# A change to a kernel

A Trainium2 kernel in Tile. Each change is traced through the code before it is run; then its result is given, and at the end why.

## The inputs

From the reference program:

~~~python
kernel_name = 'mk_metaformer_d4_conv_nhwc96_8481a1'
~~~

The reference program's inputs, by name, type and shape:

~~~text
x: float32 [4, 64, 64, 96]
L0_conv_ln_gamma: float32 [96]
L0_conv_ln_beta: float32 [96]
L0_conv_W_in: float32 [96, 4896]
L0_conv_b_in: float32 [4896]
L0_conv_W_out: float32 [96, 96]
L0_conv_b_out: float32 [96]
L0_ffn_W1: float32 [384, 96]
L0_ffn_b1: float32 [384]
L0_ffn_W2: float32 [96, 384]
L0_ffn_b2: float32 [96]
L1_conv_in_proj_w: float32 [384, 96]
L1_conv_conv_w: float32 [192, 1, 3, 3]
L1_conv_conv_b: float32 [192]
L1_conv_x_proj_weight: float32 [4, 38, 192]
L1_conv_dt_projs_weight: float32 [4, 192, 6]
L1_conv_dt_projs_bias: float32 [4, 192]
L1_conv_A_logs: float32 [768, 16]
L1_conv_Ds: float32 [768]
L1_conv_out_norm_w: float32 [192]
L1_conv_out_norm_b: float32 [192]
L1_conv_out_proj_w: float32 [96, 192]
L1_ffn_W1: float32 [384, 96]
L1_ffn_b1: float32 [384]
L1_ffn_W2: float32 [96, 384]
L1_ffn_b2: float32 [96]
L2_conv_in_proj_w: float32 [384, 96]
L2_conv_conv_w: float32 [192, 1, 3, 3]
L2_conv_conv_b: float32 [192]
L2_conv_x_proj_weight: float32 [4, 38, 192]
L2_conv_dt_projs_weight: float32 [4, 192, 6]
L2_conv_dt_projs_bias: float32 [4, 192]
L2_conv_A_logs: float32 [768, 16]
L2_conv_Ds: float32 [768]
L2_conv_out_norm_w: float32 [192]
L2_conv_out_norm_b: float32 [192]
L2_conv_out_proj_w: float32 [96, 192]
L2_ffn_W1: float32 [384, 96]
L2_ffn_b1: float32 [384]
L2_ffn_W2: float32 [96, 384]
L2_ffn_b2: float32 [96]
L3_conv_in_proj_w: float32 [384, 96]
L3_conv_conv_w: float32 [192, 1, 3, 3]
L3_conv_conv_b: float32 [192]
L3_conv_x_proj_w: float32 [4, 38, 192]
L3_conv_dt_w: float32 [4, 192, 6]
L3_conv_dt_b: float32 [4, 192]
L3_conv_A_logs: float32 [768, 16]
L3_conv_Ds: float32 [768]
L3_conv_ln_g: float32 [192]
L3_conv_ln_b: float32 [192]
L3_conv_out_proj_w: float32 [96, 192]
L3_ffn_W1: float32 [384, 96]
L3_ffn_b1: float32 [384]
L3_ffn_W2: float32 [96, 384]
L3_ffn_b2: float32 [96]
~~~

## The kernel

This version passes the check below. Parts that the changes do not touch are left out, as marked.

~~~python
from contextlib import ExitStack
import numpy as np
import concourse.bass as bass
import concourse.tile as tile
from concourse import mybir
from concourse._compat import with_exitstack
from concourse.masks import make_identity
F32 = mybir.dt.float32
F16 = mybir.dt.float16
BF16 = mybir.dt.bfloat16
F8 = mybir.dt.float8e5
AF = mybir.ActivationFunctionType
ALU = mybir.AluOpType
NB = 4
HW = 64
L = HW * HW
C = 96
NS = 16
DI = 192
R = 6
HID = 4 * C
T = 1024
MM = 512
G = MM // 128
NSTRIP = L // MM
SR = MM // HW
NSEG = L // T
PAD = HW + 2
CHUNKS = (((0, 0), (64, 1)), ((64, 0), (0, 1)), ((128, 0), (128, 1)))
NB3 = 96
NC2 = 2 * NS
XPW = NB3 + 2 * R
W_IN = 0
W_OUT = W_IN + 6 * 128
W_CW = W_OUT + 2 * C
W_CB = W_CW + 9 + 6
W_DTB = W_CB + 2
W_AL = W_DTB + 6
W_DS = W_AL + 6 * NS
W_LN = W_DS + 6
W_XP = W_LN + 4
W_SSM = W_XP + 6 * XPW
LG, LQ = C // 32, NS // 4
LT = LG * LQ
L0_GATE = 2 * C
L0_OUT = L0_GATE + C
L0_BIAS = L0_OUT + C
L0_BO = L0_BIAS + 3 * LT + 2 + 3
L0_N = L0_BO + C
F_W2 = HID
F_B1 = F_W2 + 3 * C
F_B2 = F_B1 + 3
F_N = F_B2 + C
FILL = 1536
ON_POOL = (4, 12)
def columns(lhs, rhs, place):
    n = int(np.prod(rhs.shape[1:])) * (4 if rhs.dtype == F32 else 1)
    if place is None:
        return n
    rows, cols = lhs.shape[0], int(np.prod(lhs.shape[1:]))
    return n / (max(1, 128 // max(rows, 32)) * max(1, 128 // max(cols, 32)))
class InOrder:
    def __init__(self, tc, engine):
        self.tc, self.engine, self.last = tc, engine, None
        self.columns = 0
    def __getattr__(self, name):
        f = getattr(self.engine, name)
        def call(*a, **k):
            ins = f(*a, **k).ins
            if name == "matmul":
                self.columns += columns(a[1], a[2], k.get("tile_position"))
            elif name == "transpose":
                self.columns += columns(a[1], a[2], None)
            if self.last is not None:
                self.tc.add_manual_dep(
                    ins,
                    self.last,
                    mybir.DependencyInfo(mybir.DependencyClass.NoSync, mybir.DependencyReason.DATA),
                    reason="in order",
                )
            self.last = ins.name
        return call
class Chain:
    def __init__(self, gen, need=False):
        self.gen, self.need, self.done = gen, need, False
@with_exitstack
def metaformer(ctx: ExitStack, tc: tile.TileContext, x, l0_ab, l0_rest, ssm, ffn, out):
    nc = tc.nc
    pe, act, dve, pool, sp = (
        InOrder(tc, e) for e in (nc.tensor, nc.scalar, nc.vector, nc.gpsimd, nc.sync)
    )
    pools = {
        n: ctx.enter_context(tc.tile_pool(name=f"sb{n}", bufs=n)) for n in (1, 2, 3, 4, 5, 6, 13)
    }
    dram = ctx.enter_context(tc.tile_pool(name="dram", bufs=6, space=bass.MemoryType.DRAM))
    pbc = ctx.enter_context(tc.tile_pool(name="pbc", bufs=2, space=bass.MemoryType.PSUM))
    def sb(bufs, tag, shape, dtype=F32):
        return pools[bufs].tile(shape, dtype, tag=tag, name=tag)
    def const(name, shape, dtype=F32):
        return pools[1].tile(shape, dtype, name=name)
    wides = []
    def wide():
        return wides[0].tile([128, T], F32, tag="bc", name="bc")
    banks = {"free": 2, "back": 0, "pool": pbc}
    def bank(name):
        banks["free"] -= 1
        return banks["pool"].tile([128, MM], F32, tag="ps", name=name)
    def release():
        banks["back"] += 1
    def settle():
        banks["free"] += banks["back"]
        banks["back"] = 0
    def exp_and_ln():
        act.preload_act_table_set("natural_log_exp_and_others")
    def pump(chain):
        if chain is None or chain.done:
            return False
        if callable(chain.need):
            if not chain.need():
                return False
        elif chain.need and banks["free"] < 1:
            return False
        try:
            chain.need = next(chain.gen)
        except StopIteration:
            chain.done = True
        return True
    def drain(chain, others=lambda: None, until=lambda: False):
        while chain is not None and not chain.done and not until():
            if not pump(chain):
                others()
            settle()
    exp_and_ln()
    ident = const("ident", [128, 128])
    make_identity(nc, ident)
    twice = const("twice", [128, 128])
    for k in range(2):
        p = slice(64 * k, 64 * k + 64)
        dve.tensor_copy(twice[p, 0:64], ident[p, p])
        dve.tensor_copy(twice[p, 64:128], ident[p, p])
    stacked = twice[:, 0:64]
    mod32 = sb(3, "h", [NB3, 32])
    dve.tensor_tensor(mod32, ident[0:NB3, 0:32], ident[0:NB3, 32:64], ALU.add)
    dve.tensor_tensor(mod32, mod32, ident[0:NB3, 64:96], ALU.add)
    sel = const("sel", [NB3, NS, 128], BF16)
    for n in range(NS):
        for k in range(2):
            at = NS * k + n
            dve.tensor_copy(
                sel[:, n, 64 * k : 64 * k + 64], mod32[:, at : at + 1].to_broadcast([NB3, 64])
            )
    nothing = const("nothing", [NB3, 128], BF16)
    pool.memset(nothing, 0.0)
    fold = const("fold", [128, 32])
    dve.tensor_tensor(fold, ident[:, 0:32], ident[:, 32:64], ALU.add)
    dve.tensor_tensor(fold, fold, ident[:, 64:96], ALU.add)
    dve.tensor_tensor(fold, fold, ident[:, 96:128], ALU.add)
    ones = const("ones", [128, 1])
    pool.memset(ones, 1.0)
    minus = const("minus", [128, 1])
    pool.memset(minus, -1.0)
    small = {}
    for i, e in enumerate((1e-5, 1e-6)):
        small[e] = const(f"small{i}", [128, 1])
        pool.memset(small[e], e)
    ffw = []
    for layer in range(4):
        raw = sb(3, "da", [128, F_N])
        sp.dma_start(out=raw, in_=ffn[layer])
        w1 = const(f"w1_{layer}", [C, HID], F8)
        dve.tensor_copy(w1, raw[0:C, 0:HID], saturate=False)
        w2 = const(f"w2_{layer}", [128, 3, C], F8)
        dve.tensor_copy(w2, raw[:, F_W2:F_B1].rearrange("p (h c) -> p h c", h=3), saturate=False)
        b8 = sb(3, "h", [128, 3 + C], F8)
        dve.tensor_copy(b8, raw[:, F_B1:F_N], saturate=False)
        b = const(f"b_{layer}", [128, 3 + C])
        dve.tensor_copy(b, b8)
        ffw.append((w1, w2, b))
    class Norm:
        def __init__(self):
            t = sb(13, "norm", [128, 3, G])
            self.v, self.r, self.nm = (t[:, i, :] for i in range(3))
        def measure(self, src, width, e):
            st = sb(5, "st", [128, G, 6])
            mv = sb(5, "mv", [128, G, 2])
            for g in range(G):
                dve.bn_stats(st[:, g, :], src[:, g, 0:width])
                if g % 2:
                    yield
            for g in range(G):
                dve.bn_aggr(mv[:, g, :], st[:, g, :])
            yield
            act.activation(self.v, mv[:, :, 1], AF.Identity, bias=small[e])
            act.activation(self.nm, mv[:, :, 0], AF.Copy, scale=-1.0)
            act.activation(self.r, self.v, AF.Ln)
        def settle(self):
            act.activation(self.r, self.r, AF.Exp, scale=-0.5)
            yield
            refine(self.r, self.v)
            pool.tensor_tensor(self.nm, self.nm, self.r, ALU.mult)
    def refine(r, v):
        t = sb(5, "t", [128, G])
        pool.tensor_tensor(t, r, r, ALU.mult)
        pool.tensor_tensor(t, t, v, ALU.mult)
        pool.tensor_scalar(t, t, -0.5, 1.5, ALU.mult, ALU.add)
        pool.tensor_tensor(r, r, t, ALU.mult)
    def normalise(dst, src, width, r, nm):
        for g in range(G):
            act.activation(
                dst[:, g, 0:width],
                src[:, g, 0:width],
                AF.Identity,
                bias=nm[:, g : g + 1],
                scale=r[:, g : g + 1],
            )
    def transpose_strip(ps, src, lo, hi):
        for g in range(G):
            pe.transpose(ps[0 : hi - lo, 128 * g : 128 * g + 128], src[:, g, lo:hi], ident)
    def tokens(d, s):
        return d[s * MM : (s + 1) * MM, :].rearrange("(g p) c -> p g c", p=128)
    class Weights:
        def __init__(self, layer):
            self.layer, self.xp = layer, None
            self.w = sb(2, "w", [128, W_XP])
            sp.dma_start(out=self.w, in_=ssm[layer - 1, :, 0:W_XP])
        def derive(self):
            w = self.w
            self.decay = sb(2, "decay", [128, 6 * NS])
            act.activation(self.decay, w[:, W_AL:W_DS], AF.Exp)
            dve.tensor_scalar(self.decay, self.decay, -1.0, None, ALU.mult)
            skip = sb(2, "skip", [128, 3])
            dve.tensor_tensor(skip, w[:, W_DS : W_DS + 3], w[:, W_DS + 3 : W_DS + 6], ALU.add)
            self.skip = sb(2, "skipd", [128, 3, 64])
            for c in range(3):
                dve.tensor_scalar(self.skip[:, c, :], stacked, skip[:, c : c + 1], None, ALU.mult)
        def load_xp(self):
            if self.xp is None:
                self.xp = sb(1, "xp", [128, 6 * XPW])
                sp.dma_start(out=self.xp, in_=ssm[self.layer - 1, :, W_XP:W_SSM])
        def derive_taps(self, some):
            if 0 in some:
                self.lo = sb(1, "tap_lo", [128, 9, 128])
                self.hi = sb(1, "tap_hi", [128, 6, 128])
            for t in some:
                src, dst = (ident, self.lo[:, t, :]) if t < 9 else (twice, self.hi[:, t - 9, :])
                act.activation(dst, src, AF.Copy, scale=self.w[:, W_CW + t : W_CW + t + 1])
    weights = {}
    class Image:
        pass
    def join_orders(im, s, hold):
        yr, yc = hold["in"].pop(s)
        if s + 1 < NSTRIP:
            load_y(im, s + 1, hold)
        cols_a, part_c = hold["cols"]
        yt = sb(2, "yt", [128, G, DI])
        def join(ps, g):
# ... lines 257 to 264 left out
            for r in range(2):
                for k in range(2):
                    p = slice(64 * k, 64 * k + 64)
                    v = part_c.rearrange("p (c r) -> p r c", r=HW)[p, r0 + r, :]
                    q = 64 * r + 32 * k
                    pe.matmul(
                        hi[q : q + 32], v, ident[p, p], start=False, stop=True, tile_position=(64 * k, q)
                    )
        for pair in range(2):
# ... lines 274 to 277 left out
            yield
            act.copy(yt[:, 2 * pair : 2 * pair + 2, :], ps)
            release()
            yield pair == 0
# ... lines 282 to 285 left out
    def mixer_out(im, layer, s, hold):
# ... lines 287 to 295 left out
        for i, (a, b, z) in enumerate(((0, 128, zl), (128, 192, zh))):
# ... lines 297 to 308 left out
            for v, z, m in ((g[0], zl, 128), (g[1], zh, 64)):
                pool.tensor_tensor(v[0:m], v[0:m], z[0:m], ALU.mult)
                yield
        yield True
        ps = bank("out_proj")
        for q in range(G):
            t = slice(128 * q, 128 * q + 128)
            o = ps[:, C * q : C * q + C]
            pe.matmul(o, g[0][:, t], w[:, W_OUT : W_OUT + C], start=True, stop=False)
            pe.matmul(o, g[1][0:64, t], w[0:64, W_OUT + C : W_OUT + 2 * C], start=False, stop=True)
            yield
        yield
        x1 = sb(2, "x1", [128, G, C])
        dve.tensor_tensor(x1, xr, ps[:, 0 : G * C].rearrange("p (g c) -> p g c", g=G), ALU.add)
        release()
        yield
# ... lines 325 to 327 left out
    def load_x(im, s):
        xr = sb(2, "xr", [128, G, C])
        sp.dma_start(out=xr, in_=tokens(im.x, s))
        return xr
    def load_y(im, s, hold):
        t = slice(s * MM, (s + 1) * MM)
        yr, yc = sb(3, "pad0", [128, MM]), sb(3, "pad1", [64, MM])
        sp.dma_start(out=yc, in_=im.y[2, 0:64, t])
        sp.dma_start(out=yr[0:64], in_=im.y[0, 0:64, t])
        sp.dma_start(out=yr[64:128], in_=im.y[1, 0:64, t])
        hold["in"][s] = yr, yc
    def load_z(im, s):
        t = slice(s * MM, (s + 1) * MM)
        zl, zh = sb(2, "zl", [128, MM]), sb(2, "zh", [64, MM])
        sp.dma_start(out=zl, in_=im.z[0:128, t])
        sp.dma_start(out=zh, in_=im.z[128:DI, t])
        return zl, zh, load_x(im, s)
    def measure_x(im, s, hold):
        x1 = load_x(im, s)
        yield
        yield
        norm = Norm()
        yield from norm.measure(x1, C, 1e-5)
        hold["x", s] = x1, norm
    def feed_forward(im, layer, s, hold, dst):
        w1, w2, b = ffw[layer]
        x1, norm = hold.pop(("x", s))
        yield from norm.settle()
        yield
        xh = sb(1, "xh", [128, G, C])
        normalise(xh, x1, C, norm.r, norm.nm)
        yield
        yield True
        ps = bank("ff_xt")
        transpose_strip(ps, xh, 0, C)
        yield
        yield
        yield
        xq = sb(1, "xq", [C, MM], F8)
        dve.tensor_copy(xq, ps[0:C], saturate=False)
        release()
        yield True
        hq = sb(1, "hq", [128, 3, MM], F8)
        late = None
        for i in range(3):
            ps = bank("ff_h")
            pe.matmul(ps, w1[:, 128 * i : 128 * i + 128], xq, start=True, stop=True)
            if late is not None:
                pool.tensor_copy(hq[:, i - 1, :], late, saturate=False)
            yield
            h = sb(2, "ff_h", [128, MM], F16)
            act.copy(h, ps)
            release()
            late = sb(2, "ff_h2", [128, MM], F16)
            act.activation(late, h, AF.Relu, bias=b[:, i : i + 1])
            yield i < 2
        pool.tensor_copy(hq[:, 2, :], late, saturate=False)
        yield
        yield True
        ps = bank("ff_y")
        for g in range(G):
            for i in range(3):
                pe.matmul(
                    ps[:, C * g : C * g + C],
                    hq[:, i, 128 * g : 128 * g + 128],
                    w2[:, i, :],
                    start=i == 0,
                    stop=i == 2,
                )
            if g % 2:
                yield
        y = sb(1, "ff_y", [128, G, C], F16)
        act.copy(y, ps[:, 0 : G * C].rearrange("p (g c) -> p g c", g=G))
        release()
        yield
        pool.tensor_tensor(y, y, b[:, None, 3 : 3 + C].to_broadcast([128, G, C]), ALU.add)
        yield
        x2 = sb(1, "xh", [128, G, C])
        pool.tensor_tensor(x2, x1, y, ALU.add)
        yield
        yield
        sp.dma_start(out=tokens(dst, s), in_=x2)
        if layer < 3:
            yield
            norm = hold["norm", s] = Norm()
            yield from norm.measure(x2, C, 1e-6)
    def normalise_in(im, s, hold):
# ... lines 415 to 423 left out
        ps = bank("in_xt")
        transpose_strip(ps, xh, 0, C)
        yield
        hold["xt"] = sb(1, "hq", [C, MM])
        act.copy(hold["xt"], ps[0:C])
        release()
    def project_in(im, layer, s, hold):
        w, xt = weights[layer].w, hold["xt"]
        pads = [sb(3, f"pad{i}", [128, SR + 2, PAD]) for i in range(2)]
        before = hold["pads"].get(s - 1)
        for i, p in enumerate(pads):
            pool.memset(p[:, :, 0:1], 0.0)
            pool.memset(p[:, :, PAD - 1 : PAD], 0.0)
            m = 128 if i == 0 else 64
            if s == 0:
                pool.memset(p[0:m, 0, :], 0.0)
            if s == NSTRIP - 1:
                pool.memset(p[0:m, SR + 1, :], 0.0)
        hold["pads"][s] = pads
        inner = slice(1, 1 + HW)
        for i, p in enumerate(pads):
            yield True
            ps = bank("in_proj")
            pe.matmul(ps, w[0:C, W_IN + 128 * i : W_IN + 128 * i + 128], xt, start=True, stop=True)
            yield
            v = ps.rearrange("p (h w) -> p h w", w=HW)
            m = 128 if i == 0 else 64
            act.copy(p[0:m, 1 : 1 + SR, inner], v[0:m])
            if i == 1:
                act.copy(p[64:128, 0:SR, inner], v[64:128])
            if before is not None:
                act.copy(before[i][0:m, SR + 1, inner], v[0:m, 0, :])
                act.copy(p[0:m, 0, inner], before[i][0:m, SR, inner])
            release()
        zs = []
        for i, m in ((0, 128), (1, 64)):
            yield True
            o = W_IN + 256 + 128 * i
            ps = bank("z")
            pe.matmul(ps[0:m], w[0:C, o : o + m], xt, start=True, stop=True)
            yield
            z = sb(2, "zl" if i == 0 else "zh", [m, MM])
            act.copy(z, ps[0:m])
            release()
            zs.append(z)
        hold["z"][s] = zs
    def take_in(im, layer, s, hold):
        yield from normalise_in(im, s, hold)
        yield
        yield from project_in(im, layer, s, hold)
    def gate_z(im, s, hold):
        if s < NSTRIP:
            for z in hold["z"][s]:
                act.activation(z, z, AF.Silu)
    def store_z(im, s, hold):
        if s < NSTRIP:
            t = slice(s * MM, (s + 1) * MM)
            for z, a in zip(hold["z"].pop(s), (0, 128)):
                sp.dma_start(out=im.z[a : a + z.shape[0], t], in_=z)
    def convolve(im, layer, s, hold):
# ... lines 484 to 492 left out
        for i, group in enumerate(groups):
            ps = bank("conv")
            for at, (lhs, rhs) in enumerate(group):
                pe.matmul(ps, lhs, rhs, start=at == 0, stop=at == len(group) - 1)
                yield
            v = sb(1, f"u{i}", [128, MM])
            act.copy(v, ps)
            release()
            yield i == 0
            raw.append(v)
        for i, v in enumerate(raw):
            act.activation(v, v, AF.Silu, bias=w[:, W_CB + i : W_CB + i + 1])
        gate_z(im, s + 1, hold)
        exp_and_ln()
        yield
        yield
        store_z(im, s + 1, hold)
        t = slice(s * MM, (s + 1) * MM)
        cols_a, part_c = hold["cols"]
        sp.dma_start(out=im.u[0, 0:64, t], in_=raw[0][0:64])
        sp.dma_start(out=im.u[1, 0:64, t], in_=raw[0][64:128])
        sp.dma_start(out=im.u[2, 0:64, t], in_=raw[1][0:64])
        for p, src, dst, c0, nc_ in (
            (slice(0, 128), raw[0], cols_a, 0, HW),
            (slice(0, 64), raw[1], part_c, 0, HW // 2),
            (slice(64, 128), raw[1], part_c, HW // 2, HW // 2),
        ):
            pool.tensor_copy(
                dst[p].rearrange("p (c r) -> p r c", r=HW)[:, SR * s : SR * s + SR, :],
                src[p].rearrange("p (r c) -> p r c", c=HW)[:, :, c0 : c0 + nc_],
            )
            if p.start or p.stop == 128:
                yield
        if s == NSTRIP - 1:
            yield
            sp.dma_start(out=im.u[1, 64:128, :], in_=cols_a[0:64])
            sp.dma_start(out=im.u[0, 64:128, :], in_=cols_a[64:128])
            for k in range(2):
                sp.dma_start(
                    out=im.u[2, 64:128, k * L // 2 : (k + 1) * L // 2],
                    in_=part_c[64 * k : 64 * k + 64],
                )
    def between(im, layer, dst=None):
        hold = {"in": {}, "pads": {}, "z": {}}
        new = dram.tile([L, C], F32, tag="x", name="x") if dst is None else dst
        def columns():
            return sb(1, "cols_a", [128, L]), sb(1, "part_c", [128, L // 2])
        def first():
            if layer:
                cols_a, part_c = hold["cols"] = columns()
                sp.dma_start(out=cols_a[0:64], in_=im.y[1, 64:128, :])
                sp.dma_start(out=cols_a[64:128], in_=im.y[0, 64:128, :])
                for k in range(2):
                    sp.dma_start(
                        out=part_c[64 * k : 64 * k + 64],
                        in_=im.y[2, 64:128, k * L // 2 : (k + 1) * L // 2],
                    )
                load_y(im, 0, hold)
            for _ in range(9 if layer else 3):
                yield
        yield [Chain(first())]
        done = {"y": 0, "x": 0, "end": 0}
        def joins():
            for s in range(NSTRIP):
                yield lambda: done["x"] > s - 2
                yield True
                yield from join_orders(im, s, hold)
                done["y"] += 1
        def mixers():
            for s in range(NSTRIP):
                yield lambda: done["end"] > s - 2 and (layer == 0 or done["y"] > s)
                if layer:
                    yield from mixer_out(im, layer, s, hold)
                else:
                    yield from measure_x(im, s, hold)
                done["x"] += 1
        def feeds():
            for s in range(NSTRIP):
                yield lambda: done["x"] > s
                yield from feed_forward(im, layer, s, hold, new)
                done["end"] += 1
        yield [Chain(f()) for f in (feeds, mixers, joins)[: 3 if layer else 2]]
        if dst is not None:
            return
        def second():
            if layer + 1 not in weights:
                weights[layer + 1] = Weights(layer + 1)
                for _ in range(4):
# ... lines 581 to 586 left out
            im.u = dram.tile([3, 128, L], F32, tag="u", name="u")
            im.z = dram.tile([DI, L], F32, tag="z", name="z")
            hold["cols"] = columns()
            hold["in"][0] = load_x(im, 0)
            yield
            yield
        yield [Chain(second())]
        done = {"in": 0, "out": 0}
        def takes():
            for s in range(NSTRIP):
                yield lambda: done["out"] > s - 3
                yield from take_in(im, layer + 1, s, hold)
                done["in"] += 1
        def convolves():
            yield lambda: done["in"] > 0
            gate_z(im, 0, hold)
            exp_and_ln()
            yield
            yield
            store_z(im, 0, hold)
            for s in range(NSTRIP):
                yield lambda: done["in"] > min(s + 1, NSTRIP - 1)
                yield True
                yield from convolve(im, layer + 1, s, hold)
                done["out"] += 1
        yield [Chain(f()) for f in (convolves, takes)]
    class Job:
        def __init__(self, rounds, rate=1.4):
            self.rounds, self.rate, self.credit = rounds, rate, 0.0
            self.chains, self.done = [], False
        def step(self):
            self.credit = min(self.credit + self.rate, 3.0)
            while self.credit >= 1 and not self.done:
                self.credit -= 1
                while not self.done and all(c.done for c in self.chains):
                    self.chains = next(self.rounds, None)
                    self.done = self.chains is None
                if self.done:
                    break
                for c in self.chains:
                    pump(c)
        def finish(self):
            while not self.done:
                self.step()
                settle()
    class Item:
        def __init__(self, im, layer, d, seg, chunk):
            self.im, self.layer, self.d, self.seg, self.chunk = im, layer, d, seg, chunk
            self.first, self.last = (seg == 0, seg == NSEG - 1) if d == 0 else (seg == NSEG - 1, seg == 0)
    class Segment:
        pass
    def load_segment(item):
        sg = Segment()
        t = slice(item.seg * T, (item.seg + 1) * T)
        sg.steps = False
        sg.us = [sb(4, "u", [128, T]) for _ in range(3)]
        for c in range(3):
            sp.dma_start(out=sg.us[c], in_=item.im.u[c, :, t])
        weights[item.layer].load_xp()
        sg.bs = sb(2, "bs", [NB3, T], BF16)
        sg.cs = dram.tile([2 * NC2, T], F32, tag="cs", name="cs")
        return sg
    def prepare_segment(item, sg):
        xp = weights[item.layer].xp
        rows = sg.rows = sb(1, "rows", [128, T])
        for k in range(2):
            cols = slice(k * MM, (k + 1) * MM)
            ps = bank("x_proj")
            for c in range(3):
                o = (3 * item.d + c) * XPW
                pe.matmul(
                    ps[0:XPW], xp[:, o : o + XPW], sg.us[c][:, cols], start=c == 0, stop=c == 2
                )
                if c:
                    yield
            bs = sg.bs[:, cols]
            act.copy(rows[0:XPW, cols], ps[0:XPW])
            sg.steps = k == 1
            act.copy(bs[0:32], ps[0:32])
            yield
            rem = rows[64:96, cols]
            dve.tensor_tensor(rem, ps[0:32], bs[0:32], ALU.subtract)
            release()
            yield
            for p in (32, 64):
                act.copy(bs[p : p + 32], rem)
            yield k == 0
        sp.dma_start(out=sg.cs, in_=rows[0 : 2 * NC2])
        pool.tensor_tensor(sg.bs[64:96], rows[64:96], sg.bs[64:96], ALU.subtract)
    def prepare_chunk(item):
        w, sg = weights[item.layer].w, item.sg
        i = 3 * item.d + item.chunk
        bias = w[:, W_DTB + i : W_DTB + i + 1]
        f = w[NB3 : NB3 + 2 * R, W_IN + 128 * i : W_IN + 128 * (i + 1)]
        delta, du = sb(2, "delta", [128, T]), sb(2, "du", [128, T])
        for k in range(2):
            cols = slice(k * MM, (k + 1) * MM)
            ps = bank("dt_proj")
            pe.matmul(ps, f, sg.rows[NB3 : NB3 + 2 * R, cols], start=True, stop=True)
            yield
            act.activation(delta[:, cols], ps, AF.Identity, bias=bias)
            release()
            yield k == 0
        act.activation(delta, delta, AF.Softplus)
        exp_and_ln()
        yield
        yield
        pool.tensor_tensor(du, delta, sg.us[item.chunk], ALU.mult)
        item.delta, item.du = delta, du
    def next_segment(items):
        sg = load_segment(items[0])
        for i in items:
            i.sg = sg
        yield
        yield
        yield True
        yield from prepare_segment(items[0], sg)
    def scans(stages, jobs, pac):
        items = [
            Item(im, layer, d, seg if d == 0 else NSEG - 1 - seg, chunk)
            for im, layer in stages
            for d in range(2)
            for seg in range(NSEG)
            for chunk in range(3)
        ]
        at = lambda q: items[q] if 0 <= q < len(items) else None
        sg = load_segment(items[0])
        for i in items[:3]:
            i.sg = sg
        drain(Chain(prepare_segment(items[0], sg), True))
        drain(Chain(prepare_chunk(items[0]), True))
        tiles = [(i, n) for i in items for n in range(NS)]
        last = len(tiles) - 1
        live = {}
        carries = {}
        per = 2 * NSEG * 3
        def start(i):
            if i.first:
                carries[i.chunk] = sb(2, f"carry{i.chunk}", [128, NS])
                pool.memset(carries[i.chunk], 0.0)
            i.carry = carries[i.chunk]
        def on_pool(k):
            return 0 <= k <= last and tiles[k][1] in ON_POOL
        def rows_of(i, first, dst):
            for half in range(2):
                row = first + NS * half
                sp.dma_start(
                    out=dst[64 * half : 64 * half + 64],
                    in_=i.sg.cs[row : row + 1, :].to_broadcast([64, T]),
                )
        def c_rows(k):
            i, n = tiles[k]
            c = live[k, "c"] = sb(6, "c", [128, T])
            rows_of(i, NC2 + n, c)
        def b_from_dram(k):
            i, n = tiles[k]
            b = live[k, "b"] = sb(1, "e", [128, T])
            rows_of(i, n, b)
        def times_b_on_pool(k):
            i, n = tiles[k]
            b = live[k, "b"]
            pool.tensor_tensor(b, i.du, b, ALU.mult)
        def decays(k):
            i, n = tiles[k]
            da = live[k, "da"] = wide() if on_pool(k) else sb(3, "da", [128, T])
            at = (3 * i.d + i.chunk) * NS + n
            act.activation(da, i.delta, AF.Exp, scale=weights[i.layer].decay[:, at : at + 1])
        def b_rows(k):
            i, n = tiles[k]
            b = live[k, "b"] = wide()
            for half in range(2):
                cols = slice(half * MM, (half + 1) * MM)
                pe.matmul(
                    b[:, cols], sel[:, n, :], i.sg.bs[:, cols], start=True, stop=True
                )
        def scan(k, beside):
            i, n = tiles[k]
            da, b = live.pop((k, "da")), live.pop((k, "b"))
            if not on_pool(k):
                dve.tensor_tensor(b, i.du, b, ALU.mult)
            beside()
            h = live[k, "h"] = sb(3, "h", [128, T])
            step = slice(None, None, -1 if i.d else 1)
            dve.tensor_tensor_scan(
                h[:, step],
                da[:, step],
                b[:, step],
                initial=i.carry[:, n : n + 1],
                op0=ALU.mult,
                op1=ALU.add,
            )
        def carry(k):
            i, n = tiles[k]
            if not i.last:
                end = 0 if i.d else T - 1
                act.copy(i.carry[:, n : n + 1], live[k, "h"][:, end : end + 1])
        def times_c(k):
            i, n = tiles[k]
            c = live[k, "c"]
            pool.tensor_tensor(c, live.pop((k, "h")), c, ALU.mult)
        def add_quarters(i, v, lhs, start, stop):
            for k in range(2):
                for j in range(2):
                    p = slice(64 * j, 64 * j + 64)
                    o = 64 * (j ^ k)
                    pe.matmul(
                        i.acc[o : o + 64, j * MM : (j + 1) * MM],
                        lhs[p],
                        v[p, k * MM : (k + 1) * MM],
                        start=start,
                        stop=stop,
                        tile_position=(64 * j, o),
                    )
        def accumulate(k):
            i, n = tiles[k]
            h = live.pop((k, "c"))
            if n == 0:
                i.acc = pac.tile([128, T], F32, tag="acc", name="acc")
                if i.d == 0:
                    add_quarters(i, i.sg.us[i.chunk], weights[i.layer].skip[:, i.chunk, :], True, False)
                else:
                    add_quarters(i, i.yf, stacked, True, False)
            add_quarters(i, h, stacked, False, n == NS - 1)
        def keep_busy(i, n):
            for j in range(n):
                pe.matmul(
                    i.acc[:, j % 2 * MM : (j % 2 + 1) * MM],
                    nothing,
                    sel[:, 0 : MM // 128, :],
                    start=False,
                    stop=False,
                )
        def take(i):
            i.y = sb(2, "y", [128, T])
            act.copy(i.y, i.acc)
        def store(i):
            for j in range(2):
                for k in range(2):
                    o = 64 * (j ^ k)
                    t = i.seg * T + k * MM
                    sp.dma_start(
                        out=i.im.y[i.chunk, 64 * j : 64 * j + 64, t : t + MM],
                        in_=i.y[o : o + 64, j * MM : (j + 1) * MM],
                    )
        chain = segment = None
        start(items[0])
        c_rows(0)
        c_rows(1)
        decays(0)
        decays(1)
        b_rows(0)
        b_from_dram(ON_POOL[0])
        working = []
        def work():
            while working and working[0].done:
                working.pop(0)
            if working:
                working[0].step()
        for k in range(last + 5):
            q, n = divmod(k, NS)
            if k <= last:
                item = items[q]
                nxt = at(q + 1)
                if n == 0:
                    if q % per == 0:
                        item.im.y = dram.tile([3, 128, L], F32, tag="y", name="y")
                        working += jobs[q // per]
                    if item.chunk == 2:
                        drain(segment, work, lambda: nxt.sg.steps)
                    chain = Chain(prepare_chunk(nxt), True) if nxt is not None else None
                if item.chunk == 1 and n == 4 and at(q + 2) is not None:
                    if q % per == per - 2:
                        for job in jobs[q // per][:1]:
                            while not job.done:
                                work()
                                settle()
                    segment = Chain(next_segment(items[q + 2 : q + 5]))
                if n == 8 and nxt is not None:
                    start(nxt)
                if n == 8 and nxt is not None and nxt.d == 1:
                    nxt.yf = sb(2, "y", [128, T])
                    sp.dma_start(out=nxt.yf, in_=nxt.im.y[nxt.chunk, :, nxt.seg * T : (nxt.seg + 1) * T])
            def beside():
                pump(chain)
                pump(segment)
                if n == 13:
                    drain(chain, work)
                    if item.chunk == 2:
                        drain(segment, work)
                work()
            full = items[(k - 4) // NS] if k >= 4 and (k - 4) % NS == NS - 1 else None
            if full is not None:
                take(full)
            if 0 <= k - 1 <= last:
                carry(k - 1)
            if on_pool(k + 1):
                decays(k + 1)
            if k + 2 <= last:
                c_rows(k + 2)
                if not on_pool(k + 2):
                    decays(k + 2)
            if on_pool(k + 5):
                b_from_dram(k + 5)
            if k + 1 <= last and not on_pool(k + 1):
                b_rows(k + 1)
            if 0 <= k - 1 <= last:
                times_c(k - 1)
            if on_pool(k + 2):
                times_b_on_pool(k + 2)
            before = pe.columns - (2 * MM if on_pool(k + 1) else 0)
            if k <= last:
                scan(k, beside)
            if full is not None:
                store(full)
            if 0 <= k - 3 <= last:
                fill = max(0, FILL - int(pe.columns - before)) // MM
                if tiles[k - 3][1] == NS - 1:
                    keep_busy(tiles[k - 3][0], fill)
                accumulate(k - 3)
                if tiles[k - 3][1] < NS - 1:
                    keep_busy(tiles[k - 3][0], fill)
            settle()
        while working:
            work()
            settle()
    def gated(images, job, pac):
        blocks = [sb(4, "u", [128, T]) for _ in range(4)] + [sb(2, "w", [128, T])]
        for i, v in enumerate(blocks):
            n = min(T, 3 * LT * 128 - i * T)
            sp.dma_start(out=v[0:C, 0:n], in_=l0_ab[:, i * T : i * T + n])
        rest = sb(1, "e", [128, T])
        sp.dma_start(out=rest[0:C, 0:L0_BIAS], in_=l0_rest[0:C, 0:L0_BIAS])
        bias = const("l0_bias", [128, L0_N - L0_BIAS])
        sp.dma_start(out=bias, in_=l0_rest[:, L0_BIAS:L0_N])
        def block(kind, i):
            b = kind * LT + i
            return blocks[b // 8][0:C, b % 8 * 128 : b % 8 * 128 + 128]
        def col(i):
            return bias[:, i : i + 1]
        b_out = bias[:, L0_BO - L0_BIAS : L0_N - L0_BIAS]
        class Strip:
            pass
        def load(im, s):
            st = Strip()
            st.im, st.s = im, s
            st.xr = sb(2, "x1", [128, G, C])
            sp.dma_start(out=st.xr, in_=tokens(im.src, s))
            return st
        def prepare(st):
            norm, again = Norm(), Norm()
# ... lines 937 to 941 left out
            pool.tensor_scalar(var, norm.v, -1e-6, None, ALU.add)
            pool.tensor_tensor(var, var, norm.r, ALU.mult)
            pool.tensor_tensor(var, var, norm.r, ALU.mult)
            pool.tensor_scalar(var, var, 1e-3, None, ALU.add)
            yield
# ... lines 947 to 949 left out
            refine(again.r, again.v)
            pool.tensor_tensor(norm.r, norm.r, again.r, ALU.mult)
            pool.tensor_tensor(norm.nm, norm.nm, again.r, ALU.mult)
            yield
            xh = sb(2, "bs", [128, G, C])
            normalise(xh, st.xr, C, norm.r, norm.nm)
            yield True
# ... lines 957 to 959 left out
            at = 3 * LT + 2
            rows = sb(1, ("rows", "xp")[st.s % 2], [C, 2, MM])
            st.xn, st.gate = rows[:, 0, :], rows[:, 1, :]
            act.activation(
                st.xn, ps[0:C], AF.Identity, bias=col(at + 2)[0:C], scale=col(at + 1)[0:C]
# ... lines 965 to 967 left out
            ps = bank("l0_gate")
            pe.matmul(ps[0:C], rest[0:C, L0_GATE : L0_GATE + C], st.xn, start=True, stop=True)
            yield
            act.activation(st.gate, ps[0:C], AF.Sigmoid, bias=col(at)[0:C])
# ... lines 972 to 977 left out
            for kind in range(2):
                yield True
                ps = bank("l0_dv")
                o = kind * C
                pe.matmul(ps[0:C], rest[0:C, o : o + C], st.xn, start=True, stop=True)
                yield
                b = col(3 * LT + kind)[0:C]
                if kind == 0:
                    act.activation(one[0:C, 0:MM], ps[0:C], AF.Identity, bias=b)
                else:
                    dve.scalar_tensor_tensor(
                        one[0:C, MM:T], ps[0:C], b, one[0:C, 0:MM], ALU.add, ALU.mult
                    )
                release()
            yield
            for dst, cols in ((st.delta, slice(0, MM)), (st.du, slice(MM, T))):
                for g in range(LG):
                    for q in range(4):
# ... lines 996 to 1023 left out
        acc = pac.tile([128, MM], F32, tag="sum", name="sum")
# ... lines 1025 to 1028 left out
        def project(t):
            st, i = t["st"], t["i"]
            t["ab"] = wide()
            for kind in range(2):
                pe.matmul(
                    t["ab"][:, kind * MM : (kind + 1) * MM], block(kind, i), st.xn, start=True, stop=True
                )
        def recur(t):
            st, i, ab = t["st"], t["i"], t["ab"]
            g = i // LQ
            da = sb(3, "da", [128, T])[:, 0:MM]
            dve.scalar_tensor_tensor(da, ab[:, 0:MM], col(i), st.delta[g], ALU.add, ALU.mult)
            db = ab[:, MM:T]
            dve.scalar_tensor_tensor(db, db, col(LT + i), st.du[g], ALU.add, ALU.mult)
            h = t["h"] = sb(3, "h", [128, T])[:, 0:MM]
            dve.tensor_tensor_scan(
                h, da, db, initial=st.carry[:, i : i + 1], op0=ALU.mult, op1=ALU.add
            )
        def project_c(t):
            t["c"] = pac.tile([128, MM], F32, tag="c", name="c")
            pe.matmul(t["c"], block(2, t["i"]), t["st"].xn, start=True, stop=True)
        def times_c(t):
            st, i, h = t["st"], t["i"], t["h"]
            act.copy(st.carry[:, i : i + 1], h[:, MM - 1 : MM])
            c = sb(6, "c", [128, T])[:, 0:MM]
            act.activation(c, t["c"], AF.Identity, bias=col(2 * LT + i))
            pool.tensor_tensor(c, h, c, ALU.mult)
            t["h"] = c
        def accumulate(three):
            for t in three:
                g, q = divmod(t["i"], LQ)
                pe.matmul(
                    acc[32 * g : 32 * g + 32],
                    fold,
                    t["h"],
                    start=q == 0,
                    stop=q == LQ - 1,
                    tile_position=(0, 32 * g),
                )
        order = [LQ * g + q for q in range(LQ) for g in range(LG)]
        tiles = [(im, s, i) for im, s in strips for i in order]
        made = {}
        current, coming, carry = None, st, None
        def make(k):
# ... lines 1073 to 1076 left out
            if i == 0:
                drain(ahead, help_job)
                current = coming
                if s == 0:
                    carry = sb(2, "l0_carry", [128, LT])
                    pool.memset(carry, 0.0)
                    im.x = dram.tile([L, C], F32, tag="x", name="x")
# ... lines 1084 to 1090 left out
        def help_job():
            if job is not None and not job.done:
                job.step()
# ... lines 1094 to 1120 left out
    with tc.tile_pool(name="pbig", bufs=2, space=bass.MemoryType.PSUM) as wides_pool:
        wides.append(wides_pool)
        with tc.tile_pool(name="pl0", bufs=1, space=bass.MemoryType.PSUM) as pl0:
# ... lines 1124 to 1126 left out
        for at in range(len(stages)):
# ... lines 1128 to 1133 left out
        with tc.tile_pool(name="pac", bufs=1, space=bass.MemoryType.PSUM) as pac:
            scans(stages, jobs, pac)
    with tc.tile_pool(name="pend", bufs=6, space=bass.MemoryType.PSUM) as pend:
        banks.update(free=6, back=0, pool=pend)
# ... lines 1138 to 1140 left out
    def tiles(v):
        v = v.reshape(*v.shape[:-2], LG, 32, LQ, 4)
        n = v.ndim
        v = v.transpose(*range(n - 4), n - 4, n - 2, n - 1, n - 3)
        return v.reshape(*v.shape[:-4], LT, 128)
# ... lines 1146 to 1157 left out
def _chunks(v):
    v = v.reshape(2, 2, DI, -1)
    v = [np.concatenate([v[:, o, c : c + 64] for c, o in halves], 1) for halves in CHUNKS]
    return np.stack(v, 1).transpose(2, 0, 1, 3)
# ... lines 1162 to 1166 left out
        for chunk, halves in enumerate(CHUNKS):
# ... lines 1168 to 1178 left out
        for chunk, halves in enumerate(CHUNKS):
# ... lines 1180 to 1196 left out
def _ffn(W1, b1, W2, b2):
    w = np.zeros((128, F_N), np.float32)
    w[:C, :HID] = W1.T
    w[:, F_W2:F_B1] = W2.T.reshape(3, 128, C).transpose(1, 0, 2).reshape(128, -1)
    w[:, F_B1:F_B2] = b1.reshape(3, 128).T
    w[:, F_B2:F_N] = b2
    return w
# ... lines 1204 to 1211 left out
def kernel(**inputs):
# ... lines 1213 to 1228 left out
    args = [nc.dram_tensor(n, a.shape, mybir.dt.from_np(a.dtype), kind="ExternalInput").ap() for n, a in arrays.items()]
    args.append(nc.dram_tensor("out_0", (NB * L, C), F32, kind="ExternalOutput").ap())
# ... lines 1231 to 1235 left out
~~~

## The check

Each version is built for the chip and then run in the instruction-level simulator with its race detector on. The run must end, and the outputs must be finite and agree with the reference within bounds. A version can fail by a data race, a semaphore race, a deadlock, NaN or inf, wrong values, a read of memory that it has not written, or a refusal by the build. The simulator fills memory that was never written with NaN and refuses most reads of bytes that still belong to an earlier tile. Tile gives a tile its slot at its first write; tiles of one tag take their slots in the order in which the code first writes them, while other ready work may be reordered; a deadlock over slots is found when the kernel is built. The race detector takes semaphore waits and drains, with what follows from them, as order. Queue order serves between TensorE's matmuls and transposes, except in the row-tile case below; on another engine it does not order a compute instruction's write after an earlier compute instruction's read, whatever the distance. It also counts as data races, when nothing orders them, two engines on one PSUM bank and 32-partition quadrant, reads included; two matmuls from different row tiles of one tiling mode into one bank and quadrant; and two Pool instructions in which different Q7 cores both read or both write the same 16 partitions, the cores being counted from each operand's start partition. A wait on an engine's compute instruction covers its earlier compute instructions. Most reads of SBUF or PSUM bytes last written under another tensor's name are refused, padding included.

## Change 1, to the kernel above

~~~diff
--- before.py
+++ after.py
@@ -52,7 +52,7 @@
 F_B2 = F_B1 + 3
 F_N = F_B2 + C
 FILL = 1536
-ON_POOL = (4, 12)
+ON_POOL = (4, 9, 15)
 def columns(lhs, rhs, place):
     n = int(np.prod(rhs.shape[1:])) * (4 if rhs.dtype == F32 else 1)
     if place is None:
@@ -149,6 +149,9 @@
             dve.tensor_copy(
                 sel[:, n, 64 * k : 64 * k + 64], mod32[:, at : at + 1].to_broadcast([NB3, 64])
             )
+    less = const("less", [64, 32], BF16)
+    for p in (0, 32):
+        dve.tensor_scalar(less[p : p + 32], ident[p : p + 32, p : p + 32], -1.0, None, ALU.mult)
     nothing = const("nothing", [NB3, 128], BF16)
     pool.memset(nothing, 0.0)
     fold = const("fold", [128, 32])
@@ -373,7 +376,7 @@
             ps = bank("ff_h")
             pe.matmul(ps, w1[:, 128 * i : 128 * i + 128], xq, start=True, stop=True)
             if late is not None:
-                pool.tensor_copy(hq[:, i - 1, :], late, saturate=False)
+                act.copy(hq[:, i - 1, :], late, saturate=False)
             yield
             h = sb(2, "ff_h", [128, MM], F16)
             act.copy(h, ps)
@@ -381,7 +384,7 @@
             late = sb(2, "ff_h2", [128, MM], F16)
             act.activation(late, h, AF.Relu, bias=b[:, i : i + 1])
             yield i < 2
-        pool.tensor_copy(hq[:, 2, :], late, saturate=False)
+        act.copy(hq[:, 2, :], late, saturate=False)
         yield
         yield True
         ps = bank("ff_y")
@@ -517,7 +520,7 @@
             (slice(0, 64), raw[1], part_c, 0, HW // 2),
             (slice(64, 128), raw[1], part_c, HW // 2, HW // 2),
         ):
-            pool.tensor_copy(
+            act.copy(
                 dst[p].rearrange("p (c r) -> p r c", r=HW)[:, SR * s : SR * s + SR, :],
                 src[p].rearrange("p (r c) -> p r c", c=HW)[:, :, c0 : c0 + nc_],
             )
@@ -664,15 +667,20 @@
             sg.steps = k == 1
             act.copy(bs[0:32], ps[0:32])
             yield
-            rem = rows[64:96, cols]
-            dve.tensor_tensor(rem, ps[0:32], bs[0:32], ALU.subtract)
+            for parts in (1, 2):
+                pe.matmul(ps[0:32], ident[0:32, 0:32], rows[0:32, cols], start=True, stop=False)
+                for i in range(parts):
+                    p = slice(32 * i, 32 * i + 32)
+                    pe.matmul(
+                        ps[0:32], less[p], bs[p], start=False, stop=i == parts - 1, tile_position=(32 * i, 0)
+                    )
+                yield
+                act.copy(bs[32 * parts : 32 * parts + 32], ps[0:32])
+                if parts == 1:
+                    yield
             release()
-            yield
-            for p in (32, 64):
-                act.copy(bs[p : p + 32], rem)
             yield k == 0
         sp.dma_start(out=sg.cs, in_=rows[0 : 2 * NC2])
-        pool.tensor_tensor(sg.bs[64:96], rows[64:96], sg.bs[64:96], ALU.subtract)
     def prepare_chunk(item):
         w, sg = weights[item.layer].w, item.sg
         i = 3 * item.d + item.chunk
@@ -689,6 +697,9 @@
             yield k == 0
         act.activation(delta, delta, AF.Softplus)
         exp_and_ln()
+        yield
+        yield
+        yield
         yield
         yield
         pool.tensor_tensor(du, delta, sg.us[item.chunk], ALU.mult)
@@ -725,6 +736,8 @@
                 carries[i.chunk] = sb(2, f"carry{i.chunk}", [128, NS])
                 pool.memset(carries[i.chunk], 0.0)
             i.carry = carries[i.chunk]
+        def ready(i):
+            return lambda: i.sg.steps and banks["free"] > 0
         def on_pool(k):
             return 0 <= k <= last and tiles[k][1] in ON_POOL
         def rows_of(i, first, dst):
@@ -835,7 +848,6 @@
         decays(0)
         decays(1)
         b_rows(0)
-        b_from_dram(ON_POOL[0])
         working = []
         def work():
             while working and working[0].done:
@@ -851,9 +863,7 @@
                     if q % per == 0:
                         item.im.y = dram.tile([3, 128, L], F32, tag="y", name="y")
                         working += jobs[q // per]
-                    if item.chunk == 2:
-                        drain(segment, work, lambda: nxt.sg.steps)
-                    chain = Chain(prepare_chunk(nxt), True) if nxt is not None else None
+                    chain = Chain(prepare_chunk(nxt), ready(nxt)) if nxt is not None else None
                 if item.chunk == 1 and n == 4 and at(q + 2) is not None:
                     if q % per == per - 2:
                         for job in jobs[q // per][:1]:
@@ -870,9 +880,9 @@
                 pump(chain)
                 pump(segment)
                 if n == 13:
-                    drain(chain, work)
                     if item.chunk == 2:
                         drain(segment, work)
+                    drain(chain, work)
                 work()
             full = items[(k - 4) // NS] if k >= 4 and (k - 4) % NS == NS - 1 else None
             if full is not None:
@@ -885,8 +895,8 @@
                 c_rows(k + 2)
                 if not on_pool(k + 2):
                     decays(k + 2)
-            if on_pool(k + 5):
-                b_from_dram(k + 5)
+            if on_pool(k + 4):
+                b_from_dram(k + 4)
             if k + 1 <= last and not on_pool(k + 1):
                 b_rows(k + 1)
             if 0 <= k - 1 <= last:
~~~

### Trace

1. The hunks, in order.
- `ON_POOL = (4, 9, 15)`: changes which tiles take `b` from tag "e" (SBUF, 1 slot) and `da` from tag "bc" (PSUM, 2 slots).
- `less`: new const [64, 32] BF16, two DVE writes from `ident`.
- `hq[:, i - 1, :]` and `hq[:, 2, :]`: the F16 to F8 copies move from Pool to ACT.
- `convolve`: the strided copies into `cols_a` and `part_c` move from Pool to ACT.
- `prepare_segment`: the split of `bs` moves to matmuls into `ps[0:32]` of bank "x_proj". `rem` and the Pool subtract go.
- `prepare_chunk`: three more yields before the write of `du`.
- `ready(i)`: new Python predicate.
- The prologue call `b_from_dram(ON_POOL[0])` is removed.
- The drain at n == 0 is replaced by `ready(nxt)`.
- At n == 13 the segment is drained before the chunk.
- `b_from_dram` leads by 4 trips instead of 5.

2. Tag "e". For a Pool tile K the load is at trip K-4, `times_b_on_pool` at K-2 and the scan at K. The Pool tiles are 4, 9, 15, 20, 25, 31, and so on, with loads at trips 0, 5, 11, 16, 21, 27. Is the single slot free at each load? The load for 9 is at trip 5, after scan 4. The load for 15 is at trip 11, after scan 9. The load for 20 is at trip 16, after scan 15. The smallest gap between Pool tiles is 5, one more than the lead, so no load is written ahead of its predecessor's last reader. Trip 0 has `on_pool(4)` true, which replaces the removed prologue call. Every load falls within its own item (n = 0, 5, 11), whose `sg.cs` store was written earlier.

3. Tag "bc". At trip k, `decays(k + 1)` takes `wide()` if k+1 is a Pool tile; otherwise `b_rows(k + 1)` takes it. That is one wide tile per k, with tiles k and k+1 live, which fills two slots. Tile n = 15 gets its `da` at n = 14 from its own `i.delta`. The next item's `delta` is first read by `decays(k + 2)` at n = 14, after `drain(chain, work)` at n = 13.

4. `less`. `less[0:32]` is `-ident[0:32, 0:32]` and `less[32:64]` is `-ident[32:64, 32:64]`. Input and output start on the same partition, all 64 rows are written before `scans`, and -1 and 0 are exact in BF16. The growth is 64 bytes a partition, so no space sum is formed.

5. The copies moved to ACT. `late` is written by `act.activation(late, h, AF.Relu, ...)` before each copy reads it. Tag "ff_h2" has 2 slots, and the copy of `late` i-1 is written before `late` i is first written. In `convolve` source and destination share the partition range `p` and the later dims stay inside the row. Whether `act.copy` takes `saturate=False` with an F8 output the Trainium skill does not say. This is an open chance of a build refusal, with no printed line to support it.

6. Values in `prepare_segment`, k = 0. `rows[0:108]` receives `ps[0:108]`, and `bs[0:32]` receives hi, the BF16 rounding of x.
- parts = 1: the identity matmul with `start=True` writes x to `ps[0:32]`, and `less[0:32]` adds -hi. `bs[32:64]` receives mid, the rounding of x - hi.
- parts = 2: x is written again, then -hi and -mid are added. `bs[64:96]` receives the rest.
`sel` sums rows r, r+32 and r+64 through `mod32`, which gives hi + mid + lo as before. Each `start=True` clears the written-bits of quadrant 0 only, and partitions 32 to 107 were already copied to `rows`. All 96 rows of `bs` are written for both halves. `rows[64:96]` keeps the x_proj values, and only `rows[0:64]` and `rows[96:108]` are read afterwards. The removed DVE subtract and Pool subtract guarded only `rem`, which is gone. The arithmetic is sound if the matmuls are ordered.

7. Order between ACT and PE on bank "x_proj". ACT reads `ps`, PE rewrites `ps[0:32]`, ACT reads it again. These are accesses of two engines to one tile, for which Tile places semaphores. The parts = 2 identity matmul overwrites what `act.copy(bs[32:64], ps[0:32])` read, so it waits on that copy, and the same wait covers the write of `bs[32:64]`.

8. Order between the PE instructions of parts = 2. The loop issues three in a row:
- `ident[0:32, 0:32]` by `rows[0:32]` into `ps[0:32]`;
- i = 0: `less[0:32]`, `bs[0:32]`, `tile_position=(0, 0)`, into `ps[0:32]`;
- i = 1: `less[32:64]`, `bs[32:64]`, `tile_position=(32, 0)`, into `ps[0:32]`.
The last two are both 32 by 32 tiles, so they share a tiling mode. Their row tiles are 0 and 32. Both write the same bank, quadrant 0, columns 0 to 511. Does anything order them beyond the queue? `InOrder` adds only `DependencyClass.NoSync` edges. Tile gives two TensorE instructions queue order alone. The one semaphore the i = 1 matmul could need is on ACT's write of `bs[32:64]`, which step 7 shows already met, and it says nothing of the i = 0 matmul finishing. The Trainium skill, "PSUM — Partial Sum Buffer", states that different row tiles cannot access one bank at once, that software must synchronise them, and that two such writes into one bank and quadrant raise a collision or give wrong sums. The passing code keeps clear of this by construction: `add_quarters` sends row tile 64j to bank j, and `join` sends row tile 64k to quadrant `q = 64 * r + 32 * k`. The new pair has no such separation and is a data race under the check, on every segment and both halves, first in `drain(Chain(prepare_segment(items[0], sg), True))`.

9. Scheduling changes. At chunk 2, `nxt.sg` exists, since `next_segment` sets `i.sg` on its first pump at chunk 1, n = 4. `ready` holds the chunk until `sg.steps = k == 1`, set just after the second copy into `rows`, so both halves of `rows[96:108]` are written before `dt_proj` reads them. From then on the segment takes no further bank, so draining it first at n == 13 cannot starve on the chunk's bank. Tag "rows" has 1 slot: chunk 2's two `dt_proj` matmuls are pumped ahead of the segment, which needs a bank and two yields before it writes the new `rows`. The added yields come after those matmuls. `prepare_chunk` now needs about 9 pumps, and the drain at n = 13 finishes any remainder. `Job` rounds depend on left-out lines in `mixer_out`, `join_orders`, `normalise_in` and `second`, which are not guessed at.

10. Weighing. Slots, values and initialisation close in steps 2, 3, 4, 6 and 9. A refusal of `saturate=False` on ACT, or of an F32 and BF16 mix in one accumulation group, would come first but rests on unknown builder behaviour. The row-tile pair of step 8 occurs on every schedule, at the first segment of `scans`. The forecast is that the build succeeds and the race detector reports the matmuls at `(0, 0)` and `(32, 0)` into `ps[0:32]`.

Verdict before the run: it fails with a data race (chance of passing: 7 in 100).

### Result

The version failed with a data race.

~~~text
PsumBankConflict: PSUM bank conflict (core 0): PE WRITE(x_proj_10655) and the earlier PE WRITE(x_proj_10655) both use PSUM bank 0, partitions 0-31, and nothing orders them: the earlier instruction is PE instruction #2353 and engine PE is only synchronized with PE instructions through #2350. PSUM collision: two Tensor Engine matmuls from different row tiles (stationary operands at SBUF partitions 0 and 32, tiling mode 32x32) write the same PSUM bank quadrant (partitions 0-31 and 0-31) without ordering. The PE array runs different row tiles of one tiling mode concurrently; on trn2 this is NRT error 1004 (PSUM_COLLISION) at 4 or more fp32 columns per matmul and silently wrong sums at 1-2 columns.
Prior Instruction I-10665 :  PE Matmult out=[dt.float32@x_proj_10655_set:[[512, 32], [1, 512]]] in=[dt.bfloat16@bs_10652_set:[[1024, 32], [1, 512]], dt.bfloat16@less_128_set:[[32, 32], [1, 32]]] start_tensor_calc=False stop_tensor_calc=False tile_size=(32, 32) tile_position=(0, 0) ldweights=False 
Current Instruction I-10666 :  PE Matmult out=[dt.float32@x_proj_10655_set:[[512, 32], [1, 512]]] in=[dt.bfloat16@bs_10652_set+32768:[[1024, 32], [1, 512]], dt.bfloat16@less_128_set+1024:[[32, 32], [1, 32]]] start_tensor_calc=False stop_tensor_calc=True tile_size=(32, 32) tile_position=(32, 0) ldweights=False  update:S[PE_49]+=3
~~~

## Trying a fix

Step 8 found this: I-10665 at `tile_position=(0, 0)` and I-10666 at `(32, 0)`, stationary rows 0 and 32, write x_proj_10655, bank 0, partitions 0-31; PE is synchronized only through #2350, before #2353. One 64-row matmul supplies the sum from one row tile.

~~~diff
--- before.py
+++ after.py
@@ -670,9 +670,6 @@
             for parts in (1, 2):
                 pe.matmul(ps[0:32], ident[0:32, 0:32], rows[0:32, cols], start=True, stop=False)
-                for i in range(parts):
-                    p = slice(32 * i, 32 * i + 32)
-                    pe.matmul(
-                        ps[0:32], less[p], bs[p], start=False, stop=i == parts - 1, tile_position=(32 * i, 0)
-                    )
+                p = slice(0, 32 * parts)
+                pe.matmul(ps[0:32], less[p], bs[p], start=False, stop=True, tile_position=(0, 0))
                 yield
                 act.copy(bs[32 * parts : 32 * parts + 32], ps[0:32])
~~~

`less[0:64]` stacks two negated identities, so one matmul adds -hi - mid from a row tile starting at partition 0, where the `ident` matmul also starts. No second row tile remains in the bank. `out_proj` already mixes 128 and 64 rows in one group, though a tile of 64 rows by 32 columns is not printed elsewhere. Slots and banks stay as built; a later race that the first stop hid is the main remaining risk. Chance of passing: 84 in 100.

The patched version passed the check.

The run confirms that one 64-row matmul, with its rows joined, passes the whole check; the patched version was not run on a chip. The patch cures the fault and adds no wait. It gives up only the separate second matmul and keeps the rest of the change, whose other hunks were not tested alone. The try's "a tile of 64 rows by 32 columns is not printed elsewhere" is false: `join` multiplies by `v`, 64 rows by 32 columns.

## Why change 1 failed

Two matmuls of one tiling mode from different row tiles may not write one PSUM bank and quadrant unless something beyond queue order separates them. The rule comes from the message and from the Trainium skill, "PSUM — Partial Sum Buffer", which agree, so a chip would be harmed too. Before the change these lines formed the remainder with a DVE and a Pool subtract, so no such pair of matmuls existed.

The trace in hindsight. The forecast was right, and step 8 decided it by naming the pair. Step 9's "about 9 pumps" counts the yields: `prepare_chunk` has 2 × 2 + 5 = 9 yields, so it needs 10 pumps, the `du` multiply coming in the tenth. The drain at n = 13 covers it. Steps 5 and 10 left `saturate=False` on ACT and the F32/BF16 accumulation group open; the build accepted both and the patched version keeps both, which says nothing of the chip. Step 9 left the `Job` rounds to left-out lines.

To carry over. When a change adds matmuls whose operands start at different partitions, check whether two row tiles of one tiling mode write the same PSUM bank and quadrant; queue order on TensorE does not separate them. Where the matmuls are parts of one contraction, one matmul over the joined rows avoids the pair.
